# A change to a kernel

A Trainium2 kernel in raw Bass. Each change is traced through the code before it is run; then its result is given, and at the end why.

## The inputs

From the reference program:

~~~python
kernel_name = 'mk_gnn_preln_d4_gnn_r32_34ef06'
~~~

The reference program's inputs, by name, type and shape:

~~~text
x: float32 [3125, 256]
src: int32 [53125]
dst: int32 [53125]
edge_attr_4: float32 [53125, 4]
edge_attr_64: float32 [53125, 64]
L0_gnn_gamma: float32 [256]
L0_gnn_beta: float32 [256]
L0_gnn_W1: float32 [256, 256]
L0_gnn_a_src1: float32 [4, 64]
L0_gnn_a_dst1: float32 [4, 64]
L0_gnn_b1: float32 [256]
L0_gnn_W2: float32 [256, 256]
L0_gnn_a_src2: float32 [8, 32]
L0_gnn_a_dst2: float32 [8, 32]
L0_gnn_b2: float32 [256]
L0_gnn_Wu: float32 [512, 256]
L0_gnn_bu: float32 [256]
L1_gnn_mlp_w: float32 [5, 512, 256]
L1_gnn_mlp_b: float32 [5, 256]
L1_gnn_ew1: float32 [5, 1, 128]
L1_gnn_ew2: float32 [5, 3, 128]
L1_gnn_bn_g: float32 [5, 256]
L1_gnn_bn_b: float32 [5, 256]
L2_gnn_W: float32 [256, 256]
L2_gnn_b: float32 [256]
L3_gnn_W1: float32 [256, 576]
L3_gnn_b1: float32 [256]
L3_gnn_W2: float32 [256, 256]
L3_gnn_b2: float32 [256]
L3_gnn_W_ih: float32 [768, 256]
L3_gnn_b_ih: float32 [768]
L3_gnn_W_hh: float32 [768, 256]
L3_gnn_b_hh: float32 [768]
~~~

## The kernel

This version passes the check below. Parts that the changes do not touch are left out, as marked.

~~~python
from contextlib import ExitStack
import numpy as np
import concourse.bass as bass
from concourse import mybir
F32 = mybir.dt.float32
F16 = mybir.dt.float16
BF16 = mybir.dt.bfloat16
I32 = mybir.dt.int32
U32 = mybir.dt.uint32
ALU = mybir.AluOpType
ACT = mybir.ActivationFunctionType
AX = mybir.AxisListType
ET = mybir.EngineType
P = 128
N = 3125
NT = -(-N // P)
NP = NT * P
D = 256
# ... lines 19 to 24 left out
S = GR * NB
# ... lines 26 to 42 left out
HW = 16
HD = 512
# ... lines 45 to 48 left out
KD = NP * NP
ZF = 2000
PLAN_CHUNKS = 20
ED = 64
PADSRC, PADDST = NP - 1, 4095
TRASH = 1024
EJ = EP // P
ENDS = 2
RJ = 16
REC = ED + ENDS
BIG = 1.0e30
EPS = 1e-5
LAYERS = 5
W = 400
NC = NP // W
assert NC * W == NP and NC % 2 == 0
# ... lines 65 to 69 left out
assert EJ * P == EP and EJ % (2 * RJ) == 0 and EP - E <= P and SL % BLANK == 0 and PADSRC * NP + PADDST < KD + TRASH
# ... lines 71 to 92 left out
def looped(engine, rounds, work):
    work(0)
    with engine.Fori(1, rounds) as i:
# ... lines 96 to 98 left out
def read_registers(nc, table, at, count, engine, top):
    _, values = nc.values_load_multi_w_load_instructions(
        table[0:1, bass.ds(at, count)], engines=[engine], min_val=0, max_val=top,
        skip_runtime_bounds_check_because="the table is clamped to this range when it is made")
    return values
def program(nc, a, out):
    top = ExitStack()
    with top:
        def sb(name, shape, dt, ctx=top):
            return ctx.enter_context(nc.sbuf_tensor(name, shape, dt))
        def ps(name, shape, dt, ctx):
            return ctx.enter_context(nc.psum_tensor(name, shape, dt))
        def sem(name, over_stages=False):
            handle = nc.alloc_semaphore(name=name)
            (lasting if over_stages else of_stage).append(handle)
            return handle
# ... lines 115 to 123 left out
        top.enter_context(nc.allow_non_contiguous_dma(reason="small tables and columns, once"))
# ... lines 125 to 127 left out
        ident = sb("ident", [P, P], F32)
        ident16 = sb("ident16", [P, P], F16)
# ... lines 130 to 135 left out
        group_table = sb("group_table", [1, GROUPS], I32)
        by_src_table = sb("by_src_table", [1, SL], I32)
        by_src_first = sb("by_src_first", [P, SL], F32)
        edge_place = sb("edge_place", [P, EJ], I32)
        src_step = sb("src_step", [P, S], I32)
# ... lines 141 to 148 left out
        early = top.enter_context(ExitStack())
        zeros = sb("zeros", [P, ZF], F32, early)
        waits_passed = sem("waits_passed", True)
        blank = sb("blank", [P, BLANK, REC], I32, early)
# ... lines 153 to 158 left out
        place_pre = sb("place_pre", [P, PRE], I32, early)
        number_pre = sb("number_pre", [P, PRE], F32, early)
        src_raw = sb("src_raw", [KP, KB, P], I32, early)
        dst_raw = sb("dst_raw", [KP, KB, P], I32, early)
# ... lines 163 to 167 left out
        src_all = sb("src_all", [P, EJ], I32, early)
# ... lines 169 to 172 left out
        step_dram = dram("step_dram", [S], I32)
# ... lines 174 to 176 left out
        rec_dram = dram("rec_dram", [SL * P + P, REC], I32)
        att_dram = dram("att_dram", [NP, ROW], F32)
        count_dram = dram("count_dram", [KD + TRASH, 1], F32)
        by_src = dram("by_src", [NP, NP], F16)
        with ExitStack() as ctx:
            iota_i = sb("iota_i", [P, P], I32, ctx)
            pidx_i = sb("pidx_i", [P, 1], I32, ctx)
            dst_i = sb("dst_i", [HP, HJ], I32, ctx)
            lo_i = sb("lo_i", [HP, HJ], I32, ctx)
            hi_i = sb("hi_i", [HP, HJ], I32, ctx)
# ... lines 187 to 195 left out
            with nc.Block() as block:
                @block.sync
                def _(sp):
# ... lines 199 to 205 left out
                    with sp.Fori(0, NZ) as z:
# ... lines 207 to 217 left out
                def _(dve):
# ... lines 219 to 225 left out
                    o.did(nc.vector.tensor_scalar(ident[:], iota_row[:], pidx[:, 0:1], None, ALU.is_equal))
# ... lines 227 to 234 left out
                    with dve.Fori(0, HJ // HB) as b:
# ... lines 236 to 249 left out
                def _(pe):
                    pe.wait_ge(hist_zero, 1)
                    pe.nop().then_inc(hots_used, 2)
                    with pe.Fori(0, HJ // HB) as b:
# ... lines 254 to 260 left out
        def scatter_early(pool, first, last):
            for c in range(2 * first, 2 * last):
                if c % 2 == 0:
                    pool.wait_ge(placed, c * 16)
                    pool.nop().then_inc(waits_passed, 1)
# ... lines 266 to 268 left out
        def norm_vector(dve, name, source):
            order, var_ready, root_ready, scales_ready = (sem(name + x) for x in ("_order", "_var_ready", "_root_ready", "_scales_ready"))
# ... lines 271 to 273 left out
            with dve.Fori(0, NT // 5) as i:
# ... lines 275 to 289 left out
            dve.nop().then_inc(var_ready, 1)
            dve.wait_ge(root_ready, 1)
            o.link(nc.vector.reciprocal(rstd[:], root))
            o.link(nc.vector.scalar_tensor_tensor(shift[:], mean, -1.0, rstd[:], ALU.mult, ALU.mult))
            dve.nop().then_inc(scales_ready, 1)
            return var_ready, root_ready, scales_ready
        def norm_root(act, var_ready, root_ready, scales_ready):
            act.wait_ge(var_ready, 1)
            nc.scalar.activation(norm_small[:, 3, :], norm_small[:, 2, :], ACT.Sqrt).then_inc(root_ready, 1)
            act.wait_ge(scales_ready, 1)
# ... lines 300 to 308 left out
        def apply_tiles(source, target, ready):
            for t in range(NT):
                nc.scalar.activation(target[:, t, :], source[:, t, :], ACT.Relu, bias=shift[:, t:t + 1], scale=rstd[:, t:t + 1]).then_inc(ready, 1)
        with_acc = top.enter_context(ExitStack())
        acc = sb("acc", [P, NT, ROW], F32, with_acc)
        with_h0 = top.enter_context(ExitStack())
# ... lines 315 to 320 left out
        with ExitStack() as ctx:
            col = sb("col", [NT, 8], F32, ctx)
            col_i = sb("col_i", [NT, 4], I32, ctx)
# ... lines 324 to 329 left out
            step_i = sb("step_i", [GR, NB], I32, ctx)
# ... lines 331 to 335 left out
            chunk_i = sb("chunk_i", [GR, NB], I32, ctx)
            table_i = sb("table_i", [GR, NB], I32, ctx)
            srcrow = sb("srcrow", [GR, NB, P], I32, ctx)
            dstrow = sb("dstrow", [GR, NB, P], I32, ctx)
# ... lines 340 to 348 left out
            edge_i = sb("edge_i", [P, EJ], I32, ctx)
# ... lines 350 to 355 left out
            tile_i = sb("tile_i", [NT, 1], I32, ctx)
            steps_bc = sb("steps_bc", [NT, P], F32, ctx)
            iota_s = sb("iota_s", [NT, SL], I32, ctx)
# ... lines 359 to 367 left out
            turned = [ps(f"turned{i}", [P, 512], F32, ctx) for i in range(4)]
# ... lines 369 to 376 left out
            with nc.Block() as block:
# ... lines 378 to 395 left out
                def _(pe):
# ... lines 397 to 402 left out
                    nc.tensor.matmul(few[0:GR, 96:96 + NT], first_bc[:, 0:GR], ident[0:NT, 0:NT], start=True, stop=True).then_inc(pe_few, 1)
                    n = 0
                    pe.wait_ge(key_ready, 1)
                    for b in range(KB):
                        t = nc.tensor.transpose(turned[n % 4][:, b * KP:(b + 1) * KP], key_row[:, b, :], ident[0:KP, 0:KP])
# ... lines 408 to 417 left out
                    for what, rows in (("src", src_f), ("dl", dl_row), ("last", last_row)):
                        pe.wait_ge(row_ready, 1 + n)
                        for b in range(NB):
                            t = nc.tensor.transpose(turned[n % 4][:, b * GR:(b + 1) * GR], rows[:, b, :], ident[0:GR, 0:GR])
                        t.then_inc(turned_ready, 1)
                        n += 1
                    for c in range(4):
                        pe.wait_ge(turned_used, n - 3)
                        for b in range(NB):
                            t = nc.tensor.transpose(turned[n % 4][:, b * GR:(b + 1) * GR], attrrow[:, b, :, c], ident[0:GR, 0:GR])
# ... lines 428 to 451 left out
                def _(dve):
# ... lines 453 to 455 left out
                    o.link(nc.vector.scalar_tensor_tensor(key_row[:], src_raw[:], float(NP), dst_raw[:], ALU.mult, ALU.add))
# ... lines 457 to 506 left out
                    nc.vector.tensor_copy(key_raw[:], turned[0][:, 0:CH]).then_inc(turned_used, 1)
# ... lines 508 to 573 left out
                    for n, target in enumerate(targets, 1):
                        dve.wait_ge(turned_ready, n + 1)
                        nc.vector.tensor_copy(target, turned[n % 4][:, 0:S]).then_inc(turned_used, 1)
# ... lines 577 to 588 left out
        with ExitStack() as ctx:
# ... lines 590 to 603 left out
            with nc.Block() as block:
                @block.vector
                def _(dve):
                    o = Order(dve, w_order)
                    dve.wait_ge(w_in, 160)
                    for k in range(2):
                        for n in range(2):
# ... lines 611 to 613 left out
                            at = HD + n * HW
                            o.did(nc.vector.tensor_copy(wall[:, k, at:at + 8].rearrange("p (h o) -> p h o", o=2),
                                                        score_w[:, k, n, 0:4].unsqueeze(2).broadcast_to([P, 4, 2])))
                            o.link(nc.vector.tensor_copy(wall[:, k, at + 8:at + 16], score_w[:, k, n, 4:12]))
# ... lines 618 to 655 left out
            with nc.Block() as block:
# ... lines 657 to 667 left out
                def _(pe):
                    def turn(t):
# ... lines 670 to 672 left out
                        for k in range(2):
                            m = nc.tensor.transpose(p_zT[t % 2][:, k, :], zs[:, t % 2, k * P:(k + 1) * P], ident[:])
# ... lines 675 to 709 left out
        with_h0.close()
        end_stage()
        def rounds(engine, work):
            for k in range(4):
                work(k, k, 0)
            with engine.Fori(1, GROUPS // 4 - 1) as i:
# ... lines 716 to 721 left out
        with ExitStack() as ctx:
# ... lines 723 to 725 left out
            with ExitStack() as inner:
                idx = [sb(f"idx{r}", [P, U], I32, inner) for r in range(4)]
                rows = [sb(f"rows{r}", [P, U, ROW], F32, inner) for r in range(4)]
                number = [sb(f"number{r}", [P, 4], F32, inner) for r in range(4)]
                place = [sb(f"place{r}", [P, 2, 2], I32, inner) for r in range(4)]
# ... lines 731 to 764 left out
                with nc.Block() as block:
                    @block.sync
                    def _(sp):
                        def work(g, k, i):
                            q = k % 2
                            first, n = PARTS[k]
                            if not (isinstance(g, int) and g < 2):
                                sp.wait_ge(keys_used, g - 1)
                                sp.nop().then_inc(waits_passed, 1)
# ... lines 774 to 784 left out
                    def _(act):
                        def indices(g, r):
                            nc.scalar.copy(idx[r][:], src_step[:, bass.ds(g * U, U)]).then_inc(idx_ready, 1)
                        def take_scores(g, r, i):
# ... lines 789 to 791 left out
                            nc.scalar.copy(scores[:].rearrange("p (u h) -> p u h", u=U), slots(r)).then_inc(scores_ready, 1)
                        def edge_hot(g, r):
# ... lines 794 to 801 left out
                            nc.scalar.activation(hot[r][:], away[:], ACT.Relu, bias=1.0, scale=-1.0).then_inc(hot_ready, 1)
# ... lines 803 to 807 left out
                        def work(j, k, i):
# ... lines 809 to 817 left out
                            if isinstance(j, int) and j == 3:
                                act.wait_ge(blank_ready, 2)
                                act.dma_start(rec_dram[0:SL * P, :].rearrange("(p n r) c -> p n (r c)", p=P, r=BLANK),
                                              blank[:].rearrange("p r c -> p (r c)").unsqueeze(1).broadcast_to([P, SL // BLANK, BLANK * REC])
# ... lines 822 to 831 left out
                    def _(pool):
# ... lines 833 to 836 left out
                        def pair(r, n, before):
                            pool.wait_ge(placed, before * 16)
                            pool.nop().then_inc(waits_passed, 1)
# ... lines 840 to 843 left out
                        def work(j, k, i):
# ... lines 845 to 849 left out
                            if ahead:
# ... lines 851 to 853 left out
                                pool.nop().then_inc(waits_passed, 1)
# ... lines 855 to 874 left out
                    def _(pe):
                        def turn(g):
# ... lines 877 to 879 left out
                            pe.nop().then_inc(waits_passed, 1)
                            nc.tensor.transpose(p_in[:], scores[:], ident[:]).then_inc(turned_in, 1)
                        def turn_back(g):
# ... lines 883 to 885 left out
                            nc.tensor.matmul(p_run[:].rearrange("p u h -> p (u h)"), run[:], ident[0:U * HW, 0:U * HW],
# ... lines 887 to 933 left out
                        with pe.Fori(1, GROUPS // 4 - 1) as i:
# ... lines 935 to 937 left out
                    def _(dve):
# ... lines 939 to 1098 left out
                        with dve.Fori(1, GROUPS // 4 - 1) as i:
# ... lines 1100 to 1112 left out
            with ExitStack() as inner:
# ... lines 1114 to 1123 left out
                with nc.Block() as block:
                    @block.gpsimd
                    def _(pool):
                        counts = count_dram[0:KD, :].rearrange("(n f) o -> n (f o)", f=NP)
# ... lines 1128 to 1131 left out
                    def _(dve):
# ... lines 1133 to 1138 left out
                        with dve.Fori(0, R) as i:
# ... lines 1140 to 1159 left out
                        o.link(TT(x_sb[:], x_sb[:], brow[:, HD:].unsqueeze(1).broadcast_to([P, NT, D]), ALU.add))
                    @block.scalar
                    def _(act):
                        def round_of(i):
                            for u in range(5):
                                act.wait_ge(neg_ready, i * 5 + u + 1)
                                nc.scalar.activation(neg[:, u, :], neg[:, u, :], ACT.Exp).then_inc(exp_ready, 1)
                            for u in range(5):
                                act.wait_ge(val_turned, 5 + i * 5 + u + 1)
                                nc.scalar.copy(valT[:, u], p_val[u % 2][:]).then_inc(valT_ready, 1)
                        looped(act, R, round_of)
                    @block.tensor
                    def _(pe):
                        pe.nop().then_inc(val_turned, 5)
                        def round_of(i):
                            for u in range(5):
                                t = i * 5 + u
                                pe.wait_ge(elu_ready, t + 1)
                                if u >= 2 or not is_first(i):
                                    pe.wait_ge(valT_ready, t - 1)
                                for k in range(4):
                                    m = nc.tensor.transpose(p_val[u % 2][:, k, :], val[:, u, k * P:(k + 1) * P], ident[:])
                                m.then_inc(val_turned, 1)
                                pe.wait_ge(valT_ready, t + 1)
                                if u >= 2 or not is_first(i):
                                    pe.wait_ge(x_added, t - 1)
                                for k in range(4):
                                    m = nc.tensor.matmul(p_uni[u % 2][:], valT[:, u, k, :], wu[:, k, :], start=(k == 0), stop=(k == 3))
                                m.then_inc(uni_ready, 1)
                        looped(pe, R, round_of)
        with_acc.close()
        early.close()
# ... lines 1192 to 1218 stand in the diff
                def _(act):
                    apply_tiles(x_sb, h1, s_applied)
                @block.sync
                def _(sp):
# ... lines 1223 to 1232 stand in the diff
                        if t >= 2:
                            pe.wait_ge(s_taken, t - 1)
                        pe.wait_ge(s_applied, t + 1)
                        for m in range(2):
                            k = nc.tensor.transpose(p_turn[t % 2][:, m, :], h1[:, t, m * P:(m + 1) * P], ident[:])
                        k.then_inc(s_turned, 1)
                    for t in range(NT):
                        pe.wait_ge(s_taken, NT + t - 1 if t else NT)
# ... lines 1241 to 1259 stand in the diff
            chunk_in = [sem(f"l_chunk_in{q}") for q in range(2)]
            def load_chunk(sp, l, i, q):
                sp.wait_ge(chunk_used, l * NC + i * 2 + q + 1)
                sp.nop().then_inc(waits_passed, 1)
                sp.dma_start(cbuf[q][:], by_src.rearrange("(k p) n -> p k n", p=P)[:, :, bass.ds((i * 2 + q) * W, W)]).then_inc(chunk_in[q], 16)
            def aggregate(pe, l, c, q):
                pe.wait_ge(chunk_in[q], l * (16 * NC // 2) + (c - q) * 8 + 16)
                for m in range(2):
                    pe.wait_ge(agg_ready, l * (2 * NC) + c * 2 + m + 1)
                    for k in range(NT):
                        nc.tensor.matmul(p_lo[m][:], parts[:, k, m, 1, :], cbuf[q][:, k, :], start=(k == 0), stop=(k == NT - 1))
# ... lines 1271 to 1276 stand in the diff
                    act.wait_ge(agg_ready, l * (2 * NC) + c * 2 + m + 1)
                    nc.scalar.mul(low_sb[m][:], p_lo[m][:], 1.0 / LO).then_inc(low_out, 1)
# ... lines 1279 to 1300 stand in the diff
                @block.gpsimd
                def _(pool):
                    edges = a["edges"].rearrange("(p j) c -> p j c", p=P)
                    def load(b):
                        pool.dma_start(records[b % 3][:], edges[:, b * RJ:(b + 1) * RJ, :]).then_inc(records_in[b % 3], 16)
                    load(0)
                    for b in range(EJ // RJ):
                        if b >= 2:
                            pool.wait_ge(records_out[(b + 1) % 3], (b + 1) // 3 * (16 * RJ))
                        if b + 1 < EJ // RJ:
                            load(b + 1)
                        pool.wait_ge(records_in[b % 3], b // 3 * 16 + 16)
                        for j in range(RJ):
                            at = b * RJ + j
                            nc.gpsimd.indirect_dma_start(
                                rec_dram, bass.IndirectOffsetOnAxis(ap=edge_place[:, at:at + 1].bitcast(U32), axis=0),
                                records[b % 3][:, j, :], None).then_inc(records_out[b % 3], 16)
                    for q in range(3):
                        pool.wait_ge(records_out[q], len(range(q, EJ // RJ, 3)) * (16 * RJ))
# ... lines 1320 to 1341 stand in the diff
                                pe.wait_ge(chunk_in[0], l * (16 * NC // 2) + 16)
                                pe.wait_ge(agg_ready, l * (2 * NC) + 2)
                            if k >= 0:
                                pe.wait_ge(low_ready, l * NT + k + 1)
# ... lines 1346 to 1370 stand in the diff
                        for m in range(2):
                            r = nc.scalar.activation(hT[:, m, own], hT[:, m, own], ACT.Relu, bias=bn_rs[:, 2, m:m + 1],
# ... lines 1373 to 1380 stand in the diff
                            if t < NT:
                                act.wait_ge(turned, l * NT + t + 1)
                                nc.scalar.activation(parts[:, t, :, 0, :], p_turn[t % 2][:], ACT.Copy, scale=dinv[:, t:t + 1]).then_inc(high_ready, 1)
# ... lines 1384 to 1398 stand in the diff
                    for m in range(2):
                        nc.scalar.activation(hT[:, m, :], hT[:, m, :], ACT.Identity, bias=bn_rs[:, 2, m:m + 1], scale=bn_rs[:, 1, m:m + 1])
                @block.vector
# ... lines 1402 to 1408 stand in the diff
                    o.begin(4)
                    with dve.Fori(0, LAYERS) as l:
                        o.enter(l)
                        for t in range(NT):
                            dve.wait_ge(high_ready, l * NT + t + 1)
                            if t >= 2:
                                dve.wait_ge(low_ready, l * NT + t - 1)
                            STT(rest[t % 2][:], p_turn[t % 2][:], dinv[:, t:t + 1], parts[:, t, :, 0, :], ALU.mult, ALU.subtract).then_inc(rest_ready, 1)
                        with dve.Fori(0, NC) as c:
                            sum_up(dve, l, c)
                        for c in range(NC):
                            for m in range(2):
                                if c % 2 == 0:
                                    dve.wait_ge(new_ready, l * (2 * NC) + c * 2 + 2 + 4) if m == 0 else None
                                n = min(W, N - c * W)
                                k = nc.vector.bn_stats(bn_raw[:, m, c, :], hT[:, m, c * W:c * W + n])
                        o.link(k)
                        dve.nop().then_inc(waits_passed, 1)
                        for m in range(2):
                            k = nc.vector.bn_aggr(bn_mv[:, m, :], bn_raw[:, m].rearrange("p c s -> p (c s)"))
                        o.link(k)
                        o.link(TS(bn_rs[:, 3, :], bn_mv[:, :, 1], EPS, None, ALU.add))
                        dve.nop().then_inc(var_ready, 1)
                        dve.wait_ge(root_ready, l + 1)
                        gain, offset = (bn_tab[:, bass.ds(l, 1), n, :].rearrange("p o m -> p (o m)") for n in (1, 2))
                        nc.vector.reciprocal(bn_rs[:, 1, :], bn_rs[:, 0, :]).then_inc(halfway2, 1)
                        dve.wait_ge(halfway2, l * 3 + 1)
                        TT(bn_rs[:, 1, :], bn_rs[:, 1, :], gain, ALU.mult).then_inc(halfway2, 1)
                        dve.wait_ge(halfway2, l * 3 + 2)
                        TT(bn_rs[:, 2, :], bn_mv[:, :, 0], bn_rs[:, 1, :], ALU.mult).then_inc(halfway2, 1)
# ... lines 1439 to 1445 stand in the diff
                    for t in range(NT):
                        if t >= 2:
                            pe.wait_ge(s_taken, 2 * NT + t - 1)
                        for m in range(2):
                            k = nc.tensor.transpose(p_turn[t % 2][:, m, :], hT[:, m, t * P:(t + 1) * P], ident[:])
                        k.then_inc(s_turned, 1)
                @block.vector
                def _(dve):
                    for t in range(NT):
                        dve.wait_ge(s_turned, 2 * NT + t + 1)
                        nc.vector.tensor_tensor(x_sb[:, t, :].rearrange("p (m d) -> p m d", m=2), x_sb[:, t, :].rearrange("p (m d) -> p m d", m=2),
                                                p_turn[t % 2][:], ALU.add).then_inc(s_taken, 1)
        end_stage()
        with ExitStack() as ctx:
            hx = sb("hx", [P, NT, D], F32, ctx)
            hxT = sb("hxT", [P, 2, NP], F32, ctx)
            hw_parts = sb("hw_parts", [P, NT, 2, D], F16, ctx)
            low_sb = [sb(f"g_low{q}", [P, D], F32, ctx) for q in range(2)]
            sum_sb = [sb(f"g_sum{q}", [P, D], F32, ctx) for q in range(2)]
            rest = [sb(f"g_rest{q}", [P, D], F32, ctx) for q in range(2)]
            rows = [sb(f"g_rows{q}", [P, NP], F16, ctx) for q in range(2)]
            rowsT = [sb(f"g_rowsT{q}", [P, NT, P], F16, ctx) for q in range(2)]
            gw = sb("gw", [P, 2, D], F32, ctx)
            g_brow = sb("g_brow", [P, D], F32, ctx)
            row_copy = sb("row_copy", [P, NP], F16, ctx)
            inv_deg = [sb(f"inv_deg{q}", [P, 1], F32, ctx) for q in range(2)]
            has_deg = [sb(f"has_deg{q}", [P, 1], F32, ctx) for q in range(2)]
            p_turn = [ps(f"g_p_turn{v}", [P, 2, P], F32, ctx) for v in range(2)]
            p_prod = [ps(f"g_p_prod{v}", [P, D], F32, ctx) for v in range(2)]
            p_block = [ps(f"g_p_block{v}", [P, 5, P], F16, ctx) for v in range(2)]
            p_conv = [ps(f"g_p_conv{v}", [P, 2, D], F32, ctx) for v in range(2)]
            norm_scales("n3", x_sb)
            applied = sem("g_applied")
            (g_in, g_order, turned, taken, products, hw_ready, high_ready, rest_ready, low_ready, blocks, blocks_out, conv_ready, low_out,
             x_added, counted) = (sem("g_" + x) for x in (
                 "in", "order", "turned", "taken", "products", "hw_ready", "high_ready", "rest_ready", "low_ready", "blocks", "blocks_out",
                 "conv_ready", "low_out", "x_added", "counted"))
            rows_in = [sem(f"g_rows_in{q}") for q in range(2)]
            with nc.Block() as block:
# ... lines 1485 to 1489 left out
                def _(pe):
                    def turn(t):
# ... lines 1492 to 1494 left out
                        for m in range(2):
                            k = nc.tensor.transpose(p_turn[t % 2][:, m, :], hx[:, t, m * P:(m + 1) * P], ident[:])
                        k.then_inc(turned, 1)
# ... lines 1498 to 1509 left out
                def _(act):
                    apply_tiles(x_sb, hx, applied)
                    for t in range(NT + 1):
                        if t < NT:
                            act.wait_ge(hw_ready, t + 1)
                            nc.scalar.copy(hw_parts[:, t, 0, :], hx[:, t, :]).then_inc(high_ready, 1)
                        if t > 0:
                            act.wait_ge(rest_ready, t)
                            nc.scalar.mul(hw_parts[:, t - 1, 1, :], rest[(t - 1) % 2][:], LO).then_inc(low_ready, 1)
                @block.vector
                def _(dve):
                    def take(t):
                        dve.wait_ge(turned, t + 1)
                        nc.vector.tensor_copy(hxT[:, :, t * P:(t + 1) * P], p_turn[t % 2][:]).then_inc(taken, 1)
                    def leave_rest(t):
# ... lines 1525 to 1527 left out
                        nc.vector.tensor_tensor(rest[t % 2][:], hx[:, t, :], hw_parts[:, t, 0, :], ALU.subtract).then_inc(rest_ready, 1)
# ... lines 1529 to 1538 left out
            with nc.Block() as block:
                def source_tiles(engine, work):
                    with engine.Fori(0, NT // 2) as i:
# ... lines 1542 to 1544 left out
                def _(sp):
                    def load(t, q, i):
                        sp.wait_ge(blocks, t * 5 + 5)
                        sp.nop().then_inc(waits_passed, 1)
                        sp.wait_ge(counted, t + 1)
                        sp.nop().then_inc(waits_passed, 1)
# ... lines 1551 to 1583 left out
                def _(act):
# ... lines 1585 to 1589 left out
                    def low_sums(t, q, i):
                        act.wait_ge(conv_ready, t + 1)
                        act.wait_ge(x_added, t + 1)
                        nc.scalar.mul(low_sb[q][:], p_conv[q][:, 1, :], 1.0 / LO).then_inc(low_out, 1)
# ... lines 1594 to 1600 left out
                def _(dve):
# ... lines 1602 to 1608 left out
                    def finish(t, q):
# ... lines 1610 to 1614 left out
                        dve.wait_ge(low_out, t + 1)
                        o.link(nc.vector.tensor_tensor(sum_sb[q][:], p_conv[q][:, 0, :], low_sb[q][:], ALU.add))
# ... lines 1617 to 1628 left out
        with ExitStack() as ctx:
            GL = SL // 4
            h3 = sb("h3", [P, NT, D], F32, ctx)
            h3T = sb("h3T", [P, 2, NP], F32, ctx)
            m_in = sem("m_in")
            norm_scales("n4", x_sb)
            col_dram = dram("col_dram", [NP, D], F32)
            agg_sum = sb("agg_sum", [P, NT, D], F32, ctx)
            with ExitStack() as inner:
                row_part = sb("row_part", [P, NT, D], F32, inner)
                attr_w = sb("attr_w", [P, 2, D], F32, inner)
                with ExitStack() as inmost:
# ... lines 1641 to 1643 left out
                    p_turn = [ps(f"m_p_turn{v}", [P, 2, P], F32, inmost) for v in range(2)]
                    p_parts = [[ps(f"m_p_parts{v}{n}", [P, D], F32, inmost) for n in range(2)] for v in range(2)]
                    applied, turned, taken, products, row_ready, col_ready, col_out, w_zero = (
                        sem("m_" + x) for x in ("applied", "turned", "taken", "products", "row_ready", "col_ready", "col_out", "w_zero"))
                    with nc.Block() as block:
                        @block.sync
                        def _(sp):
# ... lines 1651 to 1655 left out
                            for part in range(5):
                                sp.wait_ge(col_ready, (part + 1) * 5)
                                sp.dma_start(col_dram.rearrange("(t p) d -> p t d", p=P)[:, part * 5:part * 5 + 5, :],
                                             col_part[:, part * 5:part * 5 + 5, :]).then_inc(col_out, 16)
# ... lines 1660 to 1665 left out
                        def _(pe):
                            def turn(t):
# ... lines 1668 to 1670 left out
                                for m in range(2):
                                    k = nc.tensor.transpose(p_turn[t % 2][:, m, :], h3[:, t, m * P:(m + 1) * P], ident[:])
                                k.then_inc(turned, 1)
# ... lines 1674 to 1688 left out
                        def _(act):
                            apply_tiles(x_sb, h3, applied)
                            for t in range(NT):
                                act.wait_ge(products, t + 1)
                                nc.scalar.copy(col_part[:, t, :], p_parts[t % 2][1][:]).then_inc(col_ready, 1)
                        @block.vector
                        def _(dve):
                            def take(t):
                                dve.wait_ge(turned, t + 1)
                                nc.vector.tensor_copy(h3T[:, :, t * P:(t + 1) * P], p_turn[t % 2][:]).then_inc(taken, 1)
# ... lines 1699 to 1706 left out
                ends = [sb(f"m_ends{q}", [P, 4, ENDS], I32, inner) for q in range(2)]
                idx = [sb(f"m_idx{q}", [P, 4], I32, inner) for q in range(2)]
# ... lines 1709 to 1726 left out
                with nc.Block() as block:
                    @block.sync
                    def _(sp):
                        def load(g, q, i):
# ... lines 1731 to 1733 left out
                            sp.nop().then_inc(waits_passed, 1)
# ... lines 1735 to 1742 left out
                    def _(pool):
                        def gather(g, q):
                            pool.wait_ge(idx_ready, g + 3)
                            pool.wait_ge(pre_added, g + 1)
                            pool.nop().then_inc(waits_passed, 1)
# ... lines 1748 to 1756 left out
                    def _(pe):
                        pe.nop().then_inc(attrT_ps, 2)
                        def turn(g, q, i):
                            pe.wait_ge(attrs_in[q], i * 16 + 16)
                            pe.wait_ge(turned_sb, g)
                            for v in range(2):
                                r = nc.tensor.transpose(p_attrT[:, v, :], attrs[q][:, 2 * v:2 * v + 2, :].rearrange("p u c -> p (u c)"), ident[:])
# ... lines 1764 to 1803 left out
                    def _(act):
                        act.nop().then_inc(idx_ready, 2)
                        def prepare(g, q, i):
# ... lines 1807 to 1809 left out
                            nc.scalar.copy(idx[q][:], ends[q][:, :, 0:1].rearrange("p u o -> p (u o)")).then_inc(idx_ready, 1)
# ... lines 1811 to 1813 left out
                            nc.scalar.copy(attrT[q][:], p_attrT[:])
                            act.wait_ge(hotT_ps, g + 1)
                            nc.scalar.copy(hotT[q][:], p_hotT[:]).then_inc(turned_sb, 1)
                        def finish(g, q):
                            act.wait_ge(pre_added, g + 3)
                            nc.scalar.activation(msg[q][:], msg[q][:], ACT.Relu).then_inc(msg_ready, 1)
# ... lines 1820 to 1894 left out
            aggT = [sb(f"u_aggT{q}", [P, 2, P], F32, ctx) for q in range(2)]
# ... lines 1896 to 1904 left out
            (u_in, u_order, bias_ready, agg_ready, turns, copies, second, agg2_ready, slot_ready, gates_ps, rz_ready, rz_done, tanh_in,
             tanh_done, rows_ready) = (sem("u_" + x) for x in (
                 "in", "order", "bias_ready", "agg_ready", "turns", "copies", "second", "agg2_ready", "slot_ready", "gates_ps", "rz_ready",
# ... lines 1908 to 1916 left out
            with nc.Block() as block:
# ... lines 1918 to 1925 left out
                def _(pool):
                    def store(t, q, i):
                        pool.wait_ge(rows_ready, t + 1)
                        pool.nop().then_inc(waits_passed, 1)
                        pool.dma_start(out[bass.ds(t * P, P), :], x_sb[:, bass.ds(t, 1), :].rearrange("p o d -> p (o d)")).then_inc(stored, 16)
                    with pool.Fori(0, NT - 1) as t:
# ... lines 1932 to 1936 left out
                def _(pe):
                    pe.wait_ge(u_in, 96)
                    def turn(g, q, n, source):
                        for m in range(2):
                            r = nc.tensor.transpose(p_t[n][:, m, :], source[q][:, m * P:(m + 1) * P], ident[:])
                        r.then_inc(turns, 1)
                    def output_product(q):
                        for k in range(2):
                            r = nc.tensor.matmul(p_2[q][:], aggT[q][:, k, :], w2[:, k, :], start=(k == 0), stop=(k == 1))
                        r.then_inc(second, 1)
                    pe.wait_ge(agg_ready, 1)
# ... lines 1948 to 1952 left out
                    def work(t, q, i):
                        ahead = not (isinstance(t, int) and t == NT - 1)
                        if ahead:
                            pe.wait_ge(agg_ready, t + 2)
# ... lines 1957 to 1980 left out
                def _(act):
                    act.nop().then_inc(gates_ps, 1)
                    def take_first(t, q):
                        nc.scalar.copy(hslot[q][:], h3T[:, :, bass.ds(t * P, P)]).then_inc(slot_ready, 1)
                        act.wait_ge(turns, t * 2 + 1)
                        nc.scalar.copy(aggT[q][:], p_t[0][:]).then_inc(copies, 1)
                    def take_second(t, q):
                        act.wait_ge(turns, t * 2 + 2)
                        nc.scalar.copy(agg2T[q][:], p_t[1][:]).then_inc(copies, 1)
# ... lines 1990 to 2004 left out
                def _(dve):
# ... lines 2006 to 2011 left out
                    def copy_sums(t, q):
                        nc.vector.tensor_copy(agg[q][:], agg_sum[:, bass.ds(t, 1), :].rearrange("p o d -> p (o d)")).then_inc(agg_ready, 1)
# ... lines 2014 to 2042 left out
NAMES = {
# ... lines 2044 to 2046 left out
    "mlp_w": "L1_gnn_mlp_w", "mlp_b": "L1_gnn_mlp_b", "ew1": "L1_gnn_ew1", "ew2": "L1_gnn_ew2", "bn_g": "L1_gnn_bn_g", "bn_b": "L1_gnn_bn_b",
# ... lines 2048 to 2051 left out
def kernel(**inputs):
# ... lines 2053 to 2059 left out
    arrays = {
        "x": padded(given["x"], NP),
# ... lines 2062 to 2076 left out
~~~

## The check

Each version is built for the chip and then run in the instruction-level simulator with its race detector on. The run must end, and the outputs must be finite and agree with the reference within bounds. A version can fail by a data race, a semaphore race, a deadlock, NaN or inf, wrong values, a read of memory that it has not written, or a refusal by the build. The simulator fills memory that was never written with NaN and refuses most reads of bytes that still belong to an earlier tile.

## Change 1, to the kernel above

~~~diff
--- before.py
+++ after.py
@@ -1192,27 +1192,24 @@
         end_stage()
         with ExitStack() as ctx:
             hT = sb("hT", [P, 2, NP], F32, ctx)
-            aggT = sb("aggT", [P, 2, NP], F32, ctx)
-            parts = sb("parts", [P, NT, 2, 2, P], F16, ctx)
-            cbuf = [sb(f"cbuf{q}", [P, NT, W], F16, ctx) for q in range(2)]
-            wslot = sb("wslot", [P, 4, D], F32, ctx)
+            wtop = sb("wtop", [P, 2, D], F32, ctx)
+            wbot = sb("wbot", [P, 2, D], F32, ctx)
+            ewT_now = sb("ewT_now", [P, 2, 4], F32, ctx)
+            ewT = sb("ewT", [P, LAYERS, 2, 4], F32, ctx)
             ewslot = sb("ewslot", [4, D], F32, ctx)
             FT = sb("FT", [4, NP], F32, ctx)
             dinv_rep = sb("dinv_rep", [P, NP], F32, ctx)
-            records = [sb(f"records{q}", [P, RJ, REC], I32, ctx) for q in range(3)]
-            low_sb = [sb(f"low_sb{m}", [P, W], F32, ctx) for m in range(2)]
-            rest = [sb(f"rest{v}", [P, 2, P], F32, ctx) for v in range(2)]
             bn_tab = sb("bn_tab", [P, LAYERS, 3, 2], F32, ctx)
-            bn_raw = sb("bn_raw", [P, 2, NC, 6], F32, ctx)
-            bn_mv = sb("bn_mv", [P, 2, 2], F32, ctx)
             bn_rs = sb("bn_rs", [P, 4, 2], F32, ctx)
             dinv_dram = dram("dinv_dram", [NP], F32)
             p_hi = [ps(f"p_hi{m}", [P, W], F32, ctx) for m in range(2)]
             p_lo = [ps(f"p_lo{m}", [P, W], F32, ctx) for m in range(2)]
             p_new = [ps(f"p_new{m}", [P, W], F32, ctx) for m in range(2)]
             p_turn = [ps(f"l_p_turn{v}", [P, 2, P], F32, ctx) for v in range(2)]
-            h1 = aggT[:].rearrange("p m n -> p (m n)").rearrange("p (t d) -> p t d", d=D)
+            with_h1 = ctx.enter_context(ExitStack())
+            h1 = sb("h1", [P, NT, D], F32, with_h1)
             norm_scales("n2", x_sb)
+            ew_zero = sem("s_ew_zero")
             s_turned, s_taken, s_in, s_applied = sem("s_turned"), sem("s_taken"), sem("s_in"), sem("s_applied")
             with nc.Block() as block:
                 @block.scalar
@@ -1223,10 +1220,16 @@
                     sp.dma_start(dinv_dram.rearrange("(t p) -> p t", p=P), dinv[:]).then_inc(s_in, 16)
                     sp.wait_ge(s_in, 16)
                     sp.dma_start(dinv_rep[:], dinv_dram.partition_broadcast(P)).then_inc(s_in, 16)
+                    sp.dma_start(wbot[:], a["mlp_w"][0, D:].rearrange("(k p) d -> p k d", p=P)).then_inc(s_in, 16)
+                    sp.dma_start(wtop[:], a["mlp_w"][0, 0:D].rearrange("(k p) d -> p k d", p=P)).then_inc(s_in, 16)
+                    sp.wait_ge(ew_zero, 1)
+                    sp.dma_start(ewT[:, :, 0, 3:4], a["ew1"].rearrange("l c d -> d l c")).then_inc(s_in, 16)
+                    for c in range(3):
+                        sp.dma_start(ewT[:, :, 1, c:c + 1], a["ew2"][:, c:c + 1].rearrange("l c d -> d l c")).then_inc(s_in, 16)
                     for n, name in enumerate(("mlp_b", "bn_g", "bn_b")):
                         for m in range(2):
                             sp.dma_start(bn_tab[:, :, n, m], a[name].rearrange("l (m p) -> m p l", m=2)[m]).then_inc(s_in, 16)
-                    sp.wait_ge(s_in, 16 * 8)
+                    sp.wait_ge(s_in, 16 * 14)
                 @block.tensor
                 def _(pe):
                     for t in range(NT):
@@ -1241,19 +1244,28 @@
                         nc.tensor.transpose(p_turn[t % 2][0:4, 0, :], F_sb[:, t, :], ident[:]).then_inc(s_turned, 1)
                 @block.vector
                 def _(dve):
+                    nc.vector.memset(ewT[:], 0.0).then_inc(ew_zero, 1)
                     nc.vector.memset(bn_rs[:, 1, :], 1.0)
                     nc.vector.memset(bn_rs[:, 2, :], 0.0)
-                    nc.vector.memset(ewslot[:], 0.0)
                     for t in range(NT):
                         dve.wait_ge(s_turned, t + 1)
                         nc.vector.tensor_copy(hT[:, :, t * P:(t + 1) * P], p_turn[t % 2][:]).then_inc(s_taken, 1)
                     for t in range(NT):
                         dve.wait_ge(s_turned, NT + t + 1)
                         nc.vector.tensor_copy(FT[:, t * P:(t + 1) * P], p_turn[t % 2][0:4, 0, :]).then_inc(s_taken, 1)
+            with_h1.close()
+            parts = sb("parts", [P, NT, 2, 2, P], F16, ctx)
+            cbuf = [sb(f"cbuf{q}", [P, NT, W], F16, ctx) for q in range(2)]
+            records = [sb(f"records{q}", [P, RJ, REC], I32, ctx) for q in range(3)]
+            low_sb = [sb(f"low_sb{m}", [P, W], F32, ctx) for m in range(2)]
+            rest = [sb(f"rest{v}", [P, 2, P], F32, ctx) for v in range(2)]
+            bn_raw = sb("bn_raw", [P, 2, NC, 6], F32, ctx)
+            bn_mv = sb("bn_mv", [P, 2, 2], F32, ctx)
+            node_sum = [sb(f"node_sum{m}", [P, W], F32, ctx) for m in range(2)]
             (turned, rest_ready, high_ready, low_ready, sums, low_out, agg_ready, news, new_ready, chunk_used, scales_ready,
-             var_ready, root_ready, bn_order, scaled, w_loaded, w_used) = (sem("l_" + x) for x in (
+             var_ready, root_ready, bn_order, scaled, w_loaded, new_taken, ew_turned, ew_ready, ewT_ready, top_loaded) = (sem("l_" + x) for x in (
                  "turned", "rest_ready", "high_ready", "low_ready", "sums", "low_out", "agg_ready", "news", "new_ready", "chunk_used",
-                 "scales_ready", "var_ready", "root_ready", "bn_order", "scaled", "w_loaded", "w_used"))
+                 "scales_ready", "var_ready", "root_ready", "bn_order", "scaled", "w_loaded", "new_taken", "ew_turned", "ew_ready", "ewT_ready", "top_loaded"))
             halfway, halfway2 = sem("l_halfway"), sem("l_halfway2")
             records_in = [sem(f"l_records_in{q}") for q in range(3)]
             records_out = [sem(f"l_records_out{q}") for q in range(3)]
@@ -1271,6 +1283,14 @@
                         nc.tensor.matmul(p_hi[m][:], parts[:, k, m, 0, :], cbuf[q][:, k, :], start=(k == 0), stop=False)
                     nc.tensor.matmul(p_hi[m][:], ewslot[:, m * P:(m + 1) * P], FT[:, bass.ds(c * W, W)],
                                      start=False, stop=True).then_inc(sums, 1)
+                    if m == 0:
+                        state_product(pe, l, c)
+            def state_product(pe, l, c):
+                for m in range(2):
+                    pe.wait_ge(new_taken, l * (2 * NC) + c * 2 + m + 1)
+                    for k in range(2):
+                        r = nc.tensor.matmul(p_new[m][:], wtop[:, k, m * P:(m + 1) * P], hT[:, k, bass.ds(c * W, W)], start=(k == 0), stop=(k == 1))
+                    r.then_inc(news, 1)
             def take_low(act, l, c):
                 for m in range(2):
                     act.wait_ge(sums, l * (2 * NC) + c * 2 + m + 1)
@@ -1279,22 +1299,27 @@
                 act.nop().then_inc(chunk_used, 1)
             def sum_up(dve, l, c):
                 for m in range(2):
-                    dve.wait_ge(low_out, l * (2 * NC) + c * 2 + m + 1)
-                    part = aggT[:, m, bass.ds(c * W, W)]
-                    nc.vector.tensor_tensor(part, p_hi[m][:], low_sb[m][:], ALU.add).then_inc(halfway, 1)
-                    dve.wait_ge(halfway, l * (2 * NC) + c * 2 + m + 1)
-                    nc.vector.tensor_tensor(part, part, dinv_rep[:, bass.ds(c * W, W)], ALU.mult).then_inc(agg_ready, 1)
+                    at = l * (2 * NC) + c * 2 + m
+                    dve.wait_ge(low_out, at + 1)
+                    dve.wait_ge(new_ready, at + 1)
+                    nc.vector.tensor_tensor(node_sum[m][:], p_hi[m][:], low_sb[m][:], ALU.add).then_inc(agg_ready, 1)
+                    dve.wait_ge(agg_ready, at + 3)
+                    nc.vector.tensor_tensor(node_sum[m][:], node_sum[m][:], dinv_rep[:, bass.ds(c * W, W)], ALU.mult).then_inc(halfway, 1)
+                    dve.wait_ge(halfway, at + 1)
+                    dve.wait_ge(news, at + 1)
+                    nc.vector.tensor_tensor(node_sum[m][:], node_sum[m][:], p_new[m][:], ALU.add).then_inc(new_taken, 1)
             with nc.Block() as block:
                 @block.sync
                 def _(sp):
-                    with sp.Fori(0, LAYERS) as l:
+                    for l in range(LAYERS):
                         for q in range(2):
                             load_chunk(sp, l, 0, q)
-                        sp.wait_ge(w_used, l + 1)
-                        sp.nop().then_inc(waits_passed, 1)
-                        sp.dma_start(wslot[:], a["mlp_w"][bass.ds(l, 1)].rearrange("l (k p) d -> p (l k) d", p=P)).then_inc(w_loaded, 16)
-                        sp.dma_start(ewslot[0:3, P:D], a["ew2"][bass.ds(l, 1)].rearrange("l c d -> (l c) d")).then_inc(w_loaded, 16)
-                        sp.dma_start(ewslot[3:4, 0:P], a["ew1"][bass.ds(l, 1)].rearrange("l c d -> (l c) d")).then_inc(w_loaded, 16)
+                        if l > 0:
+                            sp.wait_ge(news, l * (2 * NC))
+                            sp.dma_start(wtop[:], a["mlp_w"][l, 0:D].rearrange("(k p) d -> p k d", p=P)).then_inc(top_loaded, 16)
+                        if l + 1 < LAYERS:
+                            sp.wait_ge(turned, (l + 1) * NT)
+                            sp.dma_start(wbot[:], a["mlp_w"][l + 1, D:].rearrange("(k p) d -> p k d", p=P)).then_inc(w_loaded, 16)
                         with sp.Fori(1, NC // 2) as i:
                             for q in range(2):
                                 load_chunk(sp, l, i, q)
@@ -1320,22 +1345,22 @@
                 @block.tensor
                 def _(pe):
                     pe.nop().then_inc(chunk_used, 2)
-                    def layer_product(l, c):
-                        pe.wait_ge(agg_ready, l * (2 * NC) + c * 2 + 4)
-                        for m in range(2):
-                            pe.wait_ge(new_ready, l * (2 * NC) + c * 2 + m + 1)
-                            for k in range(4):
-                                state = (hT if k < 2 else aggT)[:, k % 2, bass.ds(c * W, W)]
-                                r = nc.tensor.matmul(p_new[m][:], wslot[:, k, m * P:(m + 1) * P], state, start=(k == 0), stop=(k == 3))
-                            r.then_inc(news, 1)
                     with pe.Fori(0, LAYERS) as l:
+                        pe.wait_ge(w_loaded, l * 16)
+                        pe.wait_ge(ewT_ready, l + 1)
+                        pe.wait_ge(new_taken, l * (2 * NC) + 1)
+                        for k in range(2):
+                            r = nc.tensor.matmul(p_new[0][0:4, 0:D], ewT_now[:, k, :], wbot[:, k, :],
+                                                 start=(k == 0), stop=(k == 1))
+                        r.then_inc(ew_turned, 1)
                         for t in range(NT + LAG):
                             if t < NT:
                                 if t % PT == 0:
                                     pe.wait_ge(scaled, l * (NT // PT) + t // PT + 1)
                                 pe.wait_ge(rest_ready, l * NT + t + 1)
-                                for m in range(2):
-                                    r = nc.tensor.transpose(p_turn[t % 2][:, m, :], hT[:, m, t * P:(t + 1) * P], ident[:])
+                                for k in range(2):
+                                    r = nc.tensor.matmul(p_turn[t % 2][:].rearrange("p m d -> p (m d)"), hT[:, k, t * P:(t + 1) * P], wbot[:, k, :],
+                                                         start=(k == 0), stop=(k == 1))
                                 r.then_inc(turned, 1)
                             k = t - LAG
                             if k == 0:
@@ -1346,25 +1371,24 @@
                                 for m in range(2):
                                     nc.tensor.matmul(p_lo[m][:], parts[:, k, m, 1, :], cbuf[0][:, k, :], start=(k == 0), stop=(k == NT - 1))
                                     nc.tensor.matmul(p_hi[m][:], parts[:, k, m, 0, :], cbuf[0][:, k, :], start=(k == 0), stop=False)
-                        pe.wait_ge(w_loaded, l * 48 + 48)
+                        pe.wait_ge(ew_ready, l + 1)
                         for m in range(2):
                             nc.tensor.matmul(p_hi[m][:], ewslot[:, m * P:(m + 1) * P], FT[:, 0:W], start=False, stop=True).then_inc(sums, 1)
+                        pe.wait_ge(top_loaded, l * 16)
+                        state_product(pe, l, 0)
                         with pe.Fori(0, NC // 2 - 1) as i:
                             for q in (1, 0):
-                                c = i * 2 + (1 if q else 2)
-                                aggregate(pe, l, c, q)
-                                layer_product(l, c - 1)
+                                aggregate(pe, l, i * 2 + (1 if q else 2), q)
                         aggregate(pe, l, NC - 1, 1)
-                        layer_product(l, NC - 2)
-                        layer_product(l, NC - 1)
                 @block.scalar
                 def _(act):
                     act.nop().then_inc(new_ready, 2)
                     def take_new(l, c):
                         act.wait_ge(news, l * (2 * NC) + c * 2 + 2)
-                        act.nop().then_inc(waits_passed, 1)
                         for m in range(2):
-                            nc.scalar.activation(hT[:, m, bass.ds(c * W, W)], p_new[m][:], ACT.Relu,
+                            act.wait_ge(new_taken, l * (2 * NC) + c * 2 + m + 3)
+                            act.nop().then_inc(waits_passed, 1)
+                            nc.scalar.activation(hT[:, m, bass.ds(c * W, W)], node_sum[m][:], ACT.Relu,
                                                  bias=bn_tab[:, bass.ds(l, 1), 0, m]).then_inc(new_ready, 1)
                     def norm_piece(piece):
                         own = slice(piece * PT * P, (piece + 1) * PT * P)
@@ -1373,8 +1397,11 @@
                                                      scale=bn_rs[:, 1, m:m + 1])
                         r.then_inc(scaled, 1)
                     with act.Fori(0, LAYERS) as l:
+                        nc.scalar.copy(ewT_now[:], ewT[:, bass.ds(l, 1)].rearrange("p o k c -> p (o k) c")).then_inc(ewT_ready, 1)
                         act.wait_ge(scales_ready, l + 1)
                         norm_piece(0)
+                        act.wait_ge(ew_turned, l + 1)
+                        nc.scalar.copy(ewslot[:], p_new[0][0:4, 0:D]).then_inc(ew_ready, 1)
                         for t in range(NT + 1):
                             if t % PT == 0 and t // PT + 1 < NT // PT:
                                 norm_piece(t // PT + 1)
@@ -1384,15 +1411,9 @@
                             if t > 0:
                                 act.wait_ge(rest_ready, l * NT + t + 2)
                                 nc.scalar.mul(parts[:, t - 1, :, 1, :], rest[(t - 1) % 2][:], LO).then_inc(low_ready, 1)
-                        take_low(act, l, 0)
-                        with act.Fori(0, NC // 2 - 1) as i:
-                            for q in (1, 0):
-                                c = i * 2 + (1 if q else 2)
-                                take_low(act, l, c)
-                                take_new(l, c - 1)
-                        take_low(act, l, NC - 1)
-                        take_new(l, NC - 2)
-                        take_new(l, NC - 1)
+                        with act.Fori(0, NC) as c:
+                            take_low(act, l, c)
+                            take_new(l, c)
                         act.wait_ge(var_ready, l + 1)
                         nc.scalar.activation(bn_rs[:, 0, :], bn_rs[:, 3, :], ACT.Sqrt).then_inc(root_ready, 1)
                     act.wait_ge(scales_ready, LAYERS + 1)
@@ -1402,7 +1423,7 @@
                 def _(dve):
                     TT, TS, STT = nc.vector.tensor_tensor, nc.vector.tensor_scalar, nc.vector.scalar_tensor_tensor
                     dve.nop().then_inc(rest_ready, 2)
-                    dve.nop().then_inc(w_used, 1)
+                    dve.nop().then_inc(new_taken, 2)
                     dve.nop().then_inc(scales_ready, 1)
                     dve.nop().then_inc(agg_ready, 2)
                     o = Order(dve, bn_order)
@@ -1439,7 +1460,6 @@
                         dve.wait_ge(halfway2, l * 3 + 3)
                         o.link(TT(bn_rs[:, 2, :], offset, bn_rs[:, 2, :], ALU.subtract))
                         dve.nop().then_inc(scales_ready, 1)
-                        dve.nop().then_inc(w_used, 1)
             with nc.Block() as block:
                 @block.tensor
                 def _(pe):
~~~

### Trace

1. The hunks in order.
 - Buffers: `aggT`, `wslot` and the old early places go. New are `wtop`, `wbot` [P,2,D], `ewT_now`, `ewT`, and `h1` in its own stack `with_h1`. Semaphore `s_ew_zero` is new.
 - Load block (sync): two weight loads, one `ew1` load and three `ew2` loads are added; the last wait becomes 16*14.
 - Load block (vector): `memset(ewT)` with `ew_zero`; the `ewslot` memset is gone. After it `with_h1.close()`, then `parts`, `cbuf`, `records`, `low_sb`, `rest`, `bn_raw`, `bn_mv`, `node_sum`.
 - `w_used` goes; `new_taken, ew_turned, ew_ready, ewT_ready, top_loaded` come.
 - `aggregate` calls `state_product` at m == 0; `sum_up` has three operations on `node_sum[m]`.
 - Sync unrolls the layers and reloads `wtop` and `wbot`. PE replaces transposes by products with `wbot` and adds the `p_new[0][0:4, 0:D]` product. ACT copies `ewT_now` and `ewslot` and runs one `Fori(0, NC)`. DVE primes `new_taken` by 2.

2. Algebra. The old update is Wtop·h + Wbot·(dinv·(A·dinv·h + E·F)). The new `p_turn` product has lhsT `hT[:, k, 128 nodes]` and rhs `wbot[:, k, :]`, giving [node, 256], so `parts` holds dinv·(h·Wbot). `ewslot` becomes [4,256] = sum over k of `ewT_now[:, k, :]` transposed times `wbot[:, k, :]`. Old `ewslot[3, 0:P]` was `ew1`, and `ewT[:, l, 0, 3]` holds it; old `ewslot[0:3, P:D]` was `ew2`, and `ewT[:, l, 1, c]` holds it. The factor `dinv_rep` multiplies before `p_new` is added. ReLU and the bias come once, in `take_new`. The formula is the same; the high/low fp16 split still covers the aggregated values.

3. Load block counts. Loads on `s_in`: 2 + 2 + 1 + 3 + 6 = 14, as waited. The wait for 16 stands when only one load has been issued. Does the `ewT` memset clobber loaded columns? `sp.wait_ge(ew_zero, 1)` precedes all four loads, which write disjoint elements. Channel 3 of k=1 and channels 0..2 of k=0 keep the memset zero. Every byte of `ewT` is written.

4. Memory. `h1` is 25*256*4 = 25600 bytes, as was `aggT`. In the layers `aggT` is absent, and only node_sum 3200 and ewT 160 + 32 are added; the weights stay at 4096. The total falls. Can `records` or `cbuf` overwrite `h1` while PE reads it? DVE waits `s_turned` up to NT for the last `h1` transpose inside the block that ends before the layer block starts. `parts`, `cbuf` and `records` are written by their producers before use under their waits.

5. Layer start on PE. Waits: `w_loaded, l*16`, `ewT_ready, l+1`, `new_taken, l*16+1` (NC=8). For l=0 these are 0, 1, 1, with `new_taken` primed to 2. For l=1, `new_taken` >= 17 means 15 takes, numbers 0..14; take 14 is the last one on `p_new[0]`, so that bank is free. For l=4: 65 means 63 takes, the last being 62, again m=0. ACT reads `p_new[0]` after `ew_turned`, and PE waits `ew_ready, l+1` before the `ewslot` matmuls and before `state_product`. No collision there. The whole [4,256] of `ewslot` is written by the copy, so the dropped memset is not missed. Its overwrite in the next layer comes after `ew_turned, l+1`; the Trainium skill says matmuls complete in program order, so earlier reads are done. `ewT_now` is rewritten only after ACT had passed `ew_turned` of the previous layer.

6. Weight reloads. `wbot` for l+1 waits `turned, (l+1)*25`; all its readers in layer l are at or before that product. `wtop` for l waits `news, l*16`, all state products of layer l-1. PE waits `top_loaded, l*16`: 0, 16, ..., 64. Can two loads share one count in flight? The load for l=2 is issued after `news` >= 32, which follows PE passing 16. `w_loaded` is ordered likewise through `turned`. Counts are exact. Can the sync wait on `turned` starve PE? Before it the two chunk loads for i=0 are issued, and the turn loop needs only chunk 0, so it does not.

7. `sum_up`, at = 16l + 2c + m. First trip at=0: `low_out` 1, `new_ready` 1 (primed 2), add, `agg_ready` becomes 3, the wait for at+3=3 passes; multiply, `halfway` 1; `news` 1; add, `new_taken` 3. Middle, at=22 (l=1, c=3, m=0): `new_ready` >= 23 means 21 ReLUs, covering number 20, which last read `node_sum[0]`. `agg_ready` 25, `halfway` 23, `news` 23, `new_taken` 25. Last, at=79: `agg_ready` 82, `halfway` 80, `new_taken` 82. Each dependent DVE operation has a completion wait, as the Trainium skill's VectorE page demands for same-engine read-after-write.

8. Did `agg_ready` lose protection by moving to the first operation? `aggregate` waits at+1, so adds 0..at-2 are done; that add read `p_hi[m]` and `low_sb[m]`, and it had waited for `low_out`, the read of `p_lo[m]`. Both banks are free. The later operations touch only `node_sum`, `dinv_rep` and `p_new`, so nothing is lost.

9. `p_new`: `state_product` waits `new_taken` >= at+1, so take at-2, the last reader of the same m, is done. `take_new` waits `news` 2c+2, both halves' reads of `hT` chunk c, before overwriting it, and `new_taken` at+3, exactly take at. Other products read other columns. The turning products read normalized `hT`, and all `scaled` pieces are waited before the first `state_product`, which also reads it.

10. Cycle check. PE on chunk c, m=0 gives sums, then waits takes of c-1. DVE for (c-1,1) needs `low_out` and `news` of c-1 and `new_ready` of c-2. ACT gives `low_out` and `new_ready` before `take_low(c)`, and PE gives `news` of c-1 in its `state_product` of c-1. ACT at `take_low(c)`, m=1, waits for PE sums, which need DVE on c-1 and `chunk_in`, whose load waits for `chunk_used` of c-2. For c=0 the sums precede the state product. At c=7 the order is that of `aggregate`, with `state_product` after the m == 0 sum. Nothing circles. `bn_stats` at c=6 waits 12+6=18 = 2+16, met after the last ReLU.

11. Chunk recycling: ACT increments `chunk_used` after observing both sums, so `cbuf` readers have finished. Totals per layer are 8, and `load_chunk` expects l*8+2i+q+1 with prime 2. It matches.

12. Operand legality: the [4,256] and [128,256] outputs fit one 2 KiB bank, ACT and DVE alone touch PSUM besides PE, and each DVE addition has one PSUM input. The stack frees `h1` last-in, first-out.

13. Forecast: no fault is found. The riskiest new access is the small product into `p_new[0]`, between the last DVE read of one layer and the first state product of the next; it is closed by `new_taken, l*(2*NC)+1` and `ew_ready, l+1`. A pass is expected.

Verdict before the run: it passes the check (chance of passing: 85 in 100).

### Result

The version passed the check. It also gave the right result on a Trainium2 chip.

## Why change 1 passed

A near version failed with a data race:

~~~text
RaceCondition: Single-core race (core 0)
WRITE(hT) without proper synchronization with prior op READ(hT) which is PE instruction #3359, but this WRITE is only synchronized with PE instructions through #3358.
Prior Instruction I-7290 :  PE Matmult wait:S[l_new_taken]>=R[PE_tmp_7037] out=[dt.float32@p_new1_set:[[400, 128], [1, 400]]] in=[dt.float32@hT_set:[[6400, 128], [1, 400]], dt.float32@wtop_set+128:[[512, 128], [1, 128]]] start_tensor_calc=True stop_tensor_calc=False tile_size=(128, 128) tile_position=(0, 0) 
[cut]
~~~

From that version to this one:

~~~diff
--- before.py
+++ after.py
@@ -1385,4 +1385,5 @@
                     act.nop().then_inc(new_ready, 2)
                     def take_new(l, c):
+                        act.wait_ge(news, l * (2 * NC) + c * 2 + 2)
                         for m in range(2):
                             act.wait_ge(new_taken, l * (2 * NC) + c * 2 + m + 3)
~~~

`take_new` overwrites `hT` chunk c in place, and both halves of `state_product` read it. Each half m contracts over k = 0 and 1, so the m = 1 product still reads `hT[:, 0, ...]` when the m = 0 result is ready.

The ACT wait `new_taken >= l*16 + 2c + m + 3` proves take (c, m), and through DVE's `news` wait only product (c, m). At m = 0 that gives `news` = l*16 + 2c + 1. `act.wait_ge(news, l * (2 * NC) + c * 2 + 2)` adds the second product, so no PE read of chunk c remains.

The near version lacked only that wait. Its message names the pair: a WRITE of `hT` against PE #3359, I-7290, which writes `p_new1` from `hT` and `wtop` at offset 128. That is half m = 1, its start matmul, k = 0. Synchronization reached #3358, likely the last matmul of half m = 0.

The rule comes from the code and the message: one product's completion does not cover the next product's reads.

The ring counts close the rest. `sum_up` waits `new_ready, at + 1` before reusing `node_sum[m]`. `state_product` waits `new_taken` at l*16 + 2c + m + 1 before reusing `p_new[m]`. The small product waits `new_taken, l * (2 * NC) + 1`, and PE waits `ew_ready` before `p_new[0]` is rewritten.

The trace in hindsight. The forecast was right. Step 9 decided it: it tied "`news` 2c+2, both halves' reads of `hT` chunk c" to the overwrite, which is the order the near version lost. `s_in` 14 loads, `new_taken` 17 and 65 at layers 1 and 4, and the `at` = 0, 22 and 79 rows all hold. Step 13 ranked the small product into `p_new[0]` as riskiest, while the near run broke at `hT`, a place step 9 had already closed. The pass settles the cycle check of step 10 and the legality check of step 12, and the chip result agrees with the algebra of step 2. Step 9's statement that all `scaled` pieces are waited rests on `PT`, whose definition is in a left-out line: it needs `PT` to divide `NT`.

To carry over. When an input is overwritten in place by a result that now arrives per half through another engine, check that the writer waits for every product that reads the input, not only for the half it consumes.
